# A change to a kernel

A Trainium2 kernel in raw Bass. Each change is traced through the code before it is run; then its result is given, and at the end why.

## The inputs

From the reference program:

~~~python
kernel_name = 'mk_adj_preln_d4_adj_r2_af1c97'
~~~

The reference program's inputs, by name, type and shape:

~~~text
x: float32 [1354, 256]
adj: float32 [1354, 1354]
L0_gnn_weight: float32 [256, 256]
L0_gnn_learnable_diag_1: float32 [256]
L0_gnn_bias: float32 [256]
L1_gnn_W_sa: float32 [256, 256]
L1_gnn_a_sa: float32 [1, 512]
L1_gnn_W_gcnb: float32 [256, 256]
L1_gnn_b_gcnb: float32 [256]
L1_gnn_Wa: float32 [1, 512]
L1_gnn_ba: float32 [1]
L1_gnn_Wb: float32 [1, 512]
L1_gnn_bb: float32 [1]
L2_gnn_W_stack: float32 [2, 256, 512]
L3_gnn_W1: float32 [256, 64]
L3_gnn_W2: float32 [64, 64]
L3_gnn_W3: float32 [256, 64]
L3_gnn_U1: float32 [2, 256, 256]
L3_gnn_U2: float32 [2, 256, 256]
L3_gnn_U3: float32 [2, 256, 256]
L3_gnn_gamma: float32 [256]
L3_gnn_beta: float32 [256]
~~~

## The kernel

This version passes the check below. Parts that the changes do not touch are left out, as marked.

~~~python
from contextlib import ExitStack
import concourse.bass as bass
from concourse import mybir
F32 = mybir.dt.float32
F32R = mybir.dt.float32r
U32 = mybir.dt.uint32
ALU = mybir.AluOpType
ACT = mybir.ActivationFunctionType
AX = mybir.AxisListType
P = 128
N = 1354
NT = -(-N // P)
NP = NT * P
D = 256
KB = D // P
BANK = 512
CHUNKS = [(c, min(BANK, N - c)) for c in range(0, N, BANK)]
# ... lines 18 to 21 left out
PIECES = [(0, 4), (4, 8), (8, NT)]
BASE_BITS = 0x38000000
TOP_BIT = 26
# ... lines 25 to 30 stand in the diff
STR = {name: NT * k for k, name in enumerate(["L2a", "L2b", "A0", "A1"])}
GAL1A = [GA["L1b"] + 2 * t + 2 for t in range(NT)]
GAL1B = [GA["L1b"] + 2 * t + 1 for t in range(NT)]
SCO = {name: NT * k for k, name in enumerate(["L2a", "L2b", "A0", "A1"])}
MSK = {name: NT * k for k, name in enumerate(["L1a", "L2a", "L2b"])}
KEEP = {name: NT * k for k, name in enumerate(["A0", "A1"])}
WPREP = {name: k + 1 for k, name in enumerate(["L0", "L1", "L1r", "L2a", "L2b", "L3q", "L3a"])}
NORM = {name: k + 1 for k, name in enumerate(["L0", "L1", "L2", "L3", "end"])}
def wait(eng, sem, value):
    if isinstance(value, int) and value <= 0:
        return
    eng.wait_ge(sem, value)
def pipeline(eng, *steps, peel=3, first=0, ring=2):
    def turn(t, place, static):
        for lag, step in steps:
            if static and not 0 <= t - lag < NT:
                continue
            step(t - lag, (place - lag) % ring)
    for t in range(first, peel):
        turn(t, t % ring, True)
    if peel < NT:
        assert (NT - peel) % ring == 0
        with eng.Fori(peel, NT - ring + 1, ring) as t:
            for k in range(ring):
                turn(t + k, (peel + k) % ring, False)
    for t in range(NT, NT + max(lag for lag, _ in steps)):
        turn(t, t % ring, True)
# ... lines 58 to 65 left out
def build(nc, x, adjT, w0, d0, b0, w_sa, a_sa, w_gc, b_gc, wa, ba, wb, bb, w_l2, w1, w2, w3, u1, u2, u3, gamma,
          beta, out):
    with ExitStack() as ctx:
        def sb(name, shape, dt=F32, at=ctx):
            return at.enter_context(nc.sbuf_tensor(name, shape, dt))
        def sem(name):
            return ctx.enter_context(nc.semaphore(name))
        X = sb("x_rows", [P, NT, D])
# ... lines 74 to 78 left out
        with ExitStack() as whole:
            FG = sb("feat_fb", [P, NT, 2 * D], F32, whole)
# ... lines 81 to 83 left out
        with ExitStack() as whole:
            L1S = sb("e_strip", [P, 2, NP], F32, whole)
            ADJ = sb("adj_strip", [P, 2, NT, P], F32, whole)
        with ExitStack() as whole:
            UT = sb("u_turned_fb", [P, 2, 4 * KB, P], F32, whole)
        SH = sb("strip_hi_buf", [P, 2, NT, P], F32R)
        SL = sb("strip_lo_buf", [P, 2, NT, P], F32R)
        TMP = sb("tmp", [P, NP])
        with ExitStack() as whole:
            UW = sb("u_weights", [P, KB, 4 * D], F32, whole)
        WH = sb("w_hi_buf", [P, KB, 520], F32R)
        WL = sb("w_lo_buf", [P, KB, 520], F32R)
# ... lines 96 to 102 stand in the diff
        var = sb("var_eps", [P, NT])
        std = sb("std", [P, NT])
# ... lines 105 to 108 left out
        cut, mass, bits, cand, keep, zkept, rkept, target = (small[:, 7 + k, :] for k in range(8))
        den, rden, ra = (small[:, 15 + k, :] for k in range(3))
        nudged, relu_sum, sign_sum, upper, below, above, strict, ties, qlim, short, over, acc, open_, tied, bad = (
# ... lines 112 to 115 left out
        flags = sb("flags", [P, 3])
        real = sb("real_row", [P, 1])
        flag_i = sb("flag_int", [1, 3], U32)
# ... lines 119 to 126 left out
        strip = TMP[:, :].rearrange("p (j i) -> p j i", j=NT)
# ... lines 128 to 146 left out
        with ExitStack() as scope:
            E = sb("e_rows", [P, NT, N], F32, scope)
# ... lines 149 to 151 left out
            with ExitStack() as s5:
                EQ = sb("is_tie", [P, NT, N], mybir.dt.uint8, s5)
# ... lines 154 to 164 left out
        kept_t = [TMP[:, :], ET2[:, :]]
        SC = ctx.enter_context(nc.psum_tensor("scores", [P, 3 * BANK], F32))
        TP = ctx.enter_context(nc.psum_tensor("turned_ps", [P, 3 * BANK], F32))
# ... lines 168 to 184 left out
        projected = sem("projected")
        proj_hi, proj_read = sem("proj_hi"), sem("proj_read")
        strip_hi, strip_lo = sem("strip_hi"), sem("strip_lo")
        gathered, gather_read = sem("gathered"), sem("gather_read")
# ... lines 189 to 193 left out
        ld_u, ld_strip = sem("ld_u"), [sem(f"ld_strip_{b}") for b in range(2)]
        s_gathered, s_scaled, y_from_h = sem("s_gathered"), sem("s_scaled"), sem("y_from_h")
        t_gathered, t_scaled, t_turned, t_copied, t_product, t_done, flag_read = (sem(n) for n in (
            "t_gathered", "t_scaled", "t_turned", "t_copied", "t_product", "t_done", "flag_read"))
        cand_ready, act_step = sem("cand_ready"), sem("act_step")
        flag_ready, flag_sum = sem("flag_ready"), sem("flag_sum")
        general = {name: sem(f"general_{name}") for name in KEEP}
# ... lines 201 to 209 left out
        def w_rows(w):
            return w.rearrange("(k p) n -> p k n", p=P)
        def jrows(tile):
            return tile[:, 0:NP].rearrange("p (j i) -> p j i", j=NT)
# ... lines 214 to 223 left out
            return [(c, n, pbank[r // 2][1 + k][:, 0:2 * n].rearrange("p (k i) -> p k i", k=2),
                     slice(2 * k, 2 * k + 2)) for k in range(banks if n else 0)]
# ... lines 226 to 232 stand in the diff
        t_z, flag_out = TP[:, 2 * BANK:2 * BANK + D], TP[0:1, 2 * BANK + D:2 * BANK + D + 3]
        def cols(t):
            return bass.ds(t * P, P)
        @block.sync
        def _(sp):
            for k, (t0, t1) in enumerate(PIECES):
                sp.dma_start(X[:, t0:t1, :],
                             x[t0 * P:t1 * P, :].rearrange("(t p) d -> p t d", p=P)).then_inc(ld_x[k], 16)
            sp.dma_start(d1[:, :], d0.rearrange("(k p) -> p k", p=P), allow_slow_non_contiguous=True).then_inc(ld_small, 16)
            sp.dma_start(bcast[:, :], b0.rearrange("(a n) -> a n", a=1).broadcast_to([P, D])).then_inc(ld_small, 16)
            sp.dma_start(raw[:, :, 0:D], w_rows(w0)).then_inc(ld_w, 16)
            for t in range(NT):
                sp.dma_start(AT[:, t, :], adjT[t * P:(t + 1) * P, :]).then_inc(ld_adj, 16)
            sp.dma_start(abc[:, :], a_sa.broadcast_to([P, 2 * D])).then_inc(ld_l1, 16)
            sp.dma_start(bgc[:, :], b_gc.rearrange("(a n) -> a n", a=1).broadcast_to([P, D])).then_inc(ld_l1, 16)
            sp.dma_start(bab[:, 0:1], ba.rearrange("(a n) -> a n", a=1).broadcast_to([P, 1])).then_inc(ld_l1, 16)
            sp.dma_start(bab[:, 1:2], bb.rearrange("(a n) -> a n", a=1).broadcast_to([P, 1])).then_inc(ld_l1, 16)
            sp.wait_ge(turned, PJ["L0"] + NT)
            sp.dma_start(raw[:, :, 0:D], w_rows(w_gc)).then_inc(ld_w, 16)
            sp.dma_start(raw[:, :, D + 6:D + 6 + D], w_rows(w_sa)).then_inc(ld_w, 16)
            for c, (w, half) in enumerate([(wa, 0), (wb, 0), (wa, 1), (wb, 1)]):
                sp.dma_start(raw[:, :, D + c:D + c + 1],
                             w[0:1, half * D:(half + 1) * D].rearrange("a (k p) -> p k a", p=P),
                             allow_slow_non_contiguous=True).then_inc(ld_w, 16)
            sp.wait_ge(turned, PJ["L1"] + NT)
            sp.dma_start(raw[:, :, 0:64], w_rows(w1)).then_inc(ld_w, 16)
            sp.dma_start(raw[0:64, 0, 64:128], w2).then_inc(ld_w, 16)
            sp.wait_ge(w12_m, 1)
            sp.dma_start(raw[:, :, 0:2 * D], w_rows(w_l2[0])).then_inc(ld_w, 16)
            sp.wait_ge(strip_lo, STR["L2a"] + NT)
            sp.wait_ge(strip_hi, STR["L2a"] + NT)
            sp.dma_start(raw[:, :, 0:2 * D], w_rows(w_l2[1])).then_inc(ld_w, 16)
            sp.wait_ge(strip_lo, STR["L2b"] + NT)
            sp.wait_ge(strip_hi, STR["L2b"] + NT)
            sp.dma_start(raw[:, :, 128:192], w_rows(w3)).then_inc(ld_w, 16)
# ... lines 268 to 288 stand in the diff
                sp.dma_start(out[t0 * P:full * P, :].rearrange("(t p) d -> p t d", p=P),
                             Y[:, t0:full, :]).then_inc(stored, 16)
            sp.dma_start(out[full * P:N, :], Y[0:N - full * P, full, :]).then_inc(stored, 16)
            sp.wait_ge(stored, 16 * (len(PIECES) + 1))
        LD = {}
        n = 0
        for name, count in (("L0", 1), ("L1", 6), ("L1r", 2), ("L2a", 1), ("L2b", 1), ("L3q", 1), ("L3a", 2)):
# ... lines 296 to 298 left out
        def _(pool):
            pool.memset(ident[:, :], 0.0).then_inc(consts, 1)
            pool.memset(onezero[:, :, :], 0.0).then_inc(consts, 1)
# ... lines 302 to 304 left out
            pool.memset(onezero[:, :, 0:1], 1.0).then_inc(consts, 1)
            pool.memset(same_tile[:, :, 1:9], 1.0).then_inc(consts, 1)
# ... lines 307 to 319 stand in the diff
                    pool.tensor_copy(dst_hi(b), src_hi[:, 0:kb, cols(t)])
                    pool.tensor_copy(dst_lo(b), src_lo[:, 0:kb, cols(t)]).then_inc(q_staged, 1)
                return step
            def q_l2(s0):
                return stage_q(s0, KB, TH, TL, lambda b: QH[:, b, :, :], lambda b: QL[:, b, :, :])
            def q_a(s0):
                return stage_q(s0, 1, TQH, TQL, lambda b: AQH[:, b:b + 1, :], lambda b: AQL[:, b:b + 1, :])
# ... lines 327 to 333 stand in the diff
                pipeline(pool, (0, q_a(SCO[name])))
                if name == "A0":
                    pool.wait_ge(h_rows, 2 * NT)
                    pool.tensor_copy(Y[:, :, :], H[:, :, :]).then_inc(y_from_h, 1)
                    pool.wait_ge(ld_late, 32)
                    pool.tensor_tensor(X[:, :, :], X[:, :, :], bet[:, :].rearrange("p (a d) -> p a d", a=1).broadcast_to(
                        [P, NT, D]), ALU.add).then_inc(x_beta, 1)
        @block.scalar
        def _(act):
            def split_w(name, dst, src):
                act.wait_ge(raw_ready, WPREP[name])
                act.activation(dst, src, ACT.Copy).then_inc(w_hi, 1)
# ... lines 346 to 350 left out
                def step(t, r):
                    wait(act, turned, p0 + t - 3)
                    act.activation(rows_in[:, r:r + 1, :], X[:, bass.ds(t, 1), :], ACT.Relu,
                                   bias=nmr[:, bass.ds(t, 1)], scale=rstd[:, bass.ds(t, 1)]).then_inc(staged, 1)
                return step
            def stage_copy(p0, src):
                def step(t, r):
                    wait(act, turned, p0 + t - 3)
                    act.activation(rows_in[:, r:r + 1, :], src[:, bass.ds(t, 1), :], ACT.Copy).then_inc(staged, 1)
                return step
            def turn(p0):
                def step(t, r):
                    wait(act, turned, p0 + t + 1)
                    wait(act, projected, p0 + t - 2 - r % 2)
                    act.activation(hT_H[:, :, r, :], turned_bank(r % 2), ACT.Copy).then_inc(turn_hi, 1)
                return step
            def evac(p0, *parts):
                def step(t, r):
                    wait(act, projected, p0 + t + 1)
                    ins = None
                    for part in parts:
                        done = part(t, r)
                        ins = ins if done is None else done
                    ins.then_inc(proj_hi, 1)
# ... lines 375 to 392 left out
                def step(t, b):
                    wait(act, masked, MSK[name] + t + 1)
                    wait(act, gathered, GA[name] + t - 1)
                    act.activation(SH[:, b, :, :], jrows(src[b]), ACT.Copy).then_inc(strip_hi, 1)
                return step
            def exp_l2(s0):
                def step(t, b):
                    wait(act, maxed, s0 + t + 1)
                    wait(act, strip_turned, s0 + t - 1)
                    act.activation(expt[b][:, 0:N], SC[:, 0:N], ACT.Exp, bias=nmax[:, bass.ds(t, 1)],
                                   accum_out=zsum[:, bass.ds(t, 1)]).then_inc(exped, 1)
# ... lines 404 to 466 left out
            act.wait_ge(gathered, GA["L2b"] + NT)
            act.wait_ge(gather_read, GA["L2b"] + NT)
# ... lines 469 to 474 left out
            def exp_a(s0):
                def step(t, b):
                    wait(act, maxed, s0 + t + 1)
                    act.activation(E[:, bass.ds(t, 1), :], [SC, TP][b][:, 0:N], ACT.Exp, bias=nmax[:, bass.ds(t, 1)],
                                   accum_out=zsum[:, bass.ds(t, 1)]).then_inc(exped, 1)
                return step
            def coarse(name):
                out2 = UA[:, :, :].rearrange("p t d -> p (t d)")
                before = COARSE_BITS["A0"] if name == "A1" else 0
                with act.Fori(0, COARSE_BITS[name], 1) as i:
                    act.wait_ge(cand_ready, i + (before + 1))
                    for k in range(2 * ACT_TILES):
# ... lines 487 to 489 left out
                        act.activation(out2[:, (k % 2) * N:(k % 2 + 1) * N], E[:, t, :],
                                       [ACT.Relu, ACT.Sign][k % 2], bias=nudged[:, t:t + 1],
                                       accum_out=[relu_sum, sign_sum][k % 2][:, t:t + 1]).then_inc(act_step, 1)
            def strip_of_turned(name):
                def step(t, b):
                    wait(act, strip_turned, SCO[name] + t + 1)
                    wait(act, gathered, GA[name] + t - 1)
                    act.activation(ADJ[:, b, :, :], turned_a[b], ACT.Copy).then_inc(strip_hi, 1)
                return step
            def scale_s(t):
                act.wait_ge(s_gathered, min(t + 2 - t % 2, NT))
                act.activation(FG[:, t, 0:D], s_half(t), ACT.Copy, scale=rrow[:, t:t + 1])
                act.activation(FG[:, t, D:2 * D], s_half(t), ACT.Copy, scale=rcol[:, t:t + 1]).then_inc(s_scaled, 1)
            def scale_t(t):
                act.wait_ge(t_gathered, t + 1)
                if t >= 2:
                    act.wait_ge(t_turned, t - 1)
                act.activation(UR[:, t % 2, 0:D], t_bank(t)[:, 0:D], ACT.Copy, scale=rrow[:, t:t + 1])
                act.activation(UR[:, t % 2, D:2 * D], t_bank(t)[:, D:2 * D], ACT.Copy,
                               scale=rcol[:, t:t + 1]).then_inc(t_scaled, 1)
            def copy_t(t):
                act.wait_ge(t_turned, t + 1)
                if t >= 2:
                    act.wait_ge(t_product, t - 1)
                for b in range(2):
                    ins = act.activation(UT[:, t % 2, 2 * KB * b:2 * KB * (b + 1), :],
                                         OUT[b][:, :].rearrange("p (k i) -> p k i", k=2 * KB), ACT.Copy)
                ins.then_inc(t_copied, 1)
# ... lines 518 to 527 stand in the diff
            act.wait_ge(gather_read, GA["A0"] + NT)
            act.wait_ge(w_lo, WPREP["L3a"])
            project_rows(
                PJ["L3a"], stage_copy(PJ["L3a"], UA), copy_part(lambda t: H[:, bass.ds(t, 1), :], 0, D, D),
# ... lines 532 to 543 stand in the diff
            act.activation(std[:, :], var[:, :], ACT.Sqrt).then_inc(std_ready, 1)
            act.wait_ge(norm_ready, NORM["end"])
# ... lines 546 to 550 left out
        def _(pe):
            def turn(p0):
                def step(t, r):
                    b = r % 2
                    wait(pe, staged, p0 + t + 1)
                    wait(pe, turn_hi, p0 + t - 1)
                    wait(pe, turn_lo, p0 + t - 1)
                    for k in range(KB):
                        ins = pe.transpose(TP[:, BANK * b + k * P:BANK * b + (k + 1) * P],
                                           rows_in[:, r, k * P:(k + 1) * P], ident[:, :])
                    ins.then_inc(turned, 1)
# ... lines 562 to 584 left out
            def project(p0, body):
                def step(t, r):
                    wait(pe, turn_lo, p0 + t + 1)
                    wait(pe, turn_hi, p0 + t + 1)
                    body(t, r).then_inc(projected, 1)
# ... lines 590 to 600 left out
                def step(t, b):
                    wait(pe, strip_hi, STR[name] + t + 1)
                    wait(pe, strip_lo, STR[name] + t + 1)
                    wait(pe, gather_read, GA[name] + t - 1)
                    for c0, fh, fl, n in groups:
                        for m, (left, right) in enumerate([(SH, fh), (SL, fh), (SH, fl)]):
                            for j in range(NT):
                                ins = pe.matmul(OUT[b][:, c0:c0 + n], left[:, b, j, :], right[:, j, 0:n],
                                                start=(m == 0 and j == 0), stop=(m == 2 and j == NT - 1))
                    ins.then_inc(gathered, 1)
# ... lines 611 to 632 left out
                def step(t, b):
                    wait(pe, strip_hi, STR[name] + t + 1)
                    wait(pe, gather_read, GA[name] + t - 1)
                    for j in range(NT):
                        ins = pe.matmul(OUT[b][:, 0:D], ADJ[:, b, j, :], H[:, j, :], start=(j == 0), stop=(j == NT - 1))
                    ins.then_inc(gathered, 1)
                return step
            def scores_l2(s0):
                def step(t, b):
                    wait(pe, q_staged, s0 + t + 1)
                    wait(pe, exped, s0 + t)
                    for c, n in CHUNKS:
                        for m, (q, k2) in enumerate([(QH, TH), (QL, TH), (QH, TL)]):
                            for k in range(KB):
                                ins = pe.matmul(SC[:, c:c + n], q[:, b, k, :], k2[:, KB + k, c:c + n],
                                                start=(m == 0 and k == 0), stop=(m == 2 and k == KB - 1))
                    ins.then_inc(scored, 1)
                return step
            def turn_l2(s0, m0):
                def step(t, b):
                    wait(pe, exped, s0 + t + 1)
                    wait(pe, masked, m0 + t)
                    for j in range(NT):
                        ins = pe.transpose(TP[:, j * P:(j + 1) * P], expt[b][:, j * P:(j + 1) * P], ident[:, :])
                    ins.then_inc(strip_turned, 1)
                return step
            def scores_a(s0):
                def step(t, b):
                    wait(pe, q_staged, s0 + t + 1)
                    wait(pe, exped, s0 + t - 1)
                    for c, n in CHUNKS:
                        for m, (q, k2) in enumerate([(AQH, TQH), (AQL, TQH), (AQH, TQL)]):
                            ins = pe.matmul([SC, TP][b][:, c:c + n], q[:, b, :], k2[:, 1, c:c + n], start=(m == 0),
                                            stop=(m == 2))
                    ins.then_inc(scored, 1)
                return step
            def turn_a(name):
                def step(t, b):
                    wait(pe, kept, KEEP[name] + t + 1)
                    wait(pe, strip_hi, STR[name] + t - 1)
                    for j in range(NT):
                        ins = pe.transpose(turned_a[b][:, j, :], kept_t[b][:, j * P:(j + 1) * P], ident[:, :])
                    ins.then_inc(strip_turned, 1)
# ... lines 676 to 688 left out
            pe.wait_ge(gather_read, GA["L0"] + NT)
# ... lines 690 to 718 left out
            for name in ("L2a", "L2b"):
                pe.wait_ge(w_lo, WPREP[name])
                pe.wait_ge(w12_d, 1)
                pe.wait_ge(gather_read, GA[name])
                pe.wait_ge(masked, MSK[name])
                if name != "L2a":
                    pe.wait_ge(exped, SCO[name])
# ... lines 726 to 728 left out
                pipeline(pe, (0, scores_l2(SCO[name])), (1, turn_l2(SCO[name], MSK[name])), (2, gather(name, one)))
            def gather_s(t):
                pe.wait_ge(ld_strip[t % 2], 16 * (t // 2 + 1))
                for j in range(NT):
# ... lines 733 to 743 stand in the diff
                if t >= 1:
                    pe.wait_ge(t_copied, t)
                for b, rows in enumerate([FG[:, t, :], UR[:, t % 2, :]]):
                    for k in range(2 * KB):
                        ins = pe.transpose(OUT[b][:, k * P:(k + 1) * P], rows[:, k * P:(k + 1) * P], ident[:, :])
                ins.then_inc(t_turned, 1)
            def project_t(t):
                pe.wait_ge(t_copied, t + 1)
                if t >= 1:
                    pe.wait_ge(t_done, t)
                for c in range(4):
                    for k in range(KB):
                        pe.matmul(t_z, UT[:, t % 2, KB * c + k, :], UW[:, k, c * D:(c + 1) * D],
# ... lines 757 to 765 stand in the diff
                blocks_read(PJ["L3a"], t, r)
                turned_blocks(t, r, VQH, VQL, 2)
# ... lines 768 to 774 left out
            for name, pj in (("A0", "L3q"), ("A1", "L3a")):
                pe.wait_ge(proj_read, PJ[pj] + NT)
                pe.wait_ge(proj_hi, PJ[pj] + NT)
                pipeline(pe, (0, scores_a(SCO[name])))
                pe.wait_ge(exped, SCO[name] + NT)
                if name == "A0":
                    pe.wait_ge(h_rows, 2 * NT)
# ... lines 782 to 801 stand in the diff
                    raised(name, 1)
                pipeline(pe, (0, turn_a(name)), (1, gather_whole(name)))
                if name == "A0":
                    pe.wait_ge(w_lo, WPREP["L3a"])
                    pe.wait_ge(gather_read, GA["A0"] + NT)
                    project_rows(PJ["L3a"], proj_l3a)
        @block.vector
        def _(dve):
            seq = [0]
            def then(ins):
                seq[0] += 1
                ins.then_inc(dve_seq, 1)
                dve.wait_ge(dve_seq, seq[0])
            base = {}
            def chain(s, per_tile):
# ... lines 817 to 824 left out
            def norm_stats(name):
# ... lines 826 to 831 left out
                dve.scalar_tensor_tensor(out=nmr[:, :], in0=mv[:, :, 0], scalar=-1.0, in1=rstd[:, :], op0=ALU.mult,
                                         op1=ALU.mult).then_inc(norm_ready, 1)
            def split_w(name, dst, src, hi):
                dve.wait_ge(w_hi, WPREP[name])
                dve.tensor_tensor(dst, src, hi.bitcast(F32), ALU.subtract).then_inc(w_lo, 1)
            def turn(p0):
                def step(t, r):
                    wait(dve, turn_hi, p0 + t + 1)
                    wait(dve, projected, p0 + t - 2 - r % 2)
                    dve.tensor_tensor(hT_L[:, :, r, :], turned_bank(r % 2), hT_H[:, :, r, :].bitcast(F32),
                                      ALU.subtract).then_inc(turn_lo, 1)
                return step
            tick_at = [-1]
            def tick():
                tick_at[0] += 1
                return dve.memset(ticks[:, tick_at[0]:tick_at[0] + 1], 0.0)
            def mark(s):
                tick().then_inc(s, 1)
            def evac(p0, body):
                def step(t, r):
                    wait(dve, projected, p0 + t + 1)
                    wait(dve, proj_hi, p0 + t + 1)
                    body(t, r).then_inc(proj_read, 1)
# ... lines 855 to 862 left out
            def lo(dst, src, hi):
                return dve.tensor_tensor(dst, src, hi.bitcast(F32), ALU.subtract)
            def read(g0, body):
                def step(t, b):
                    wait(dve, gathered, g0 + t + 1)
                    body(t, b).then_inc(gather_read, 1)
                return step
# ... lines 870 to 945 left out
            def read_l1a(t):
# ... lines 947 to 954 left out
                dve.scalar_tensor_tensor(out=U1B[:, t, :], in0=OUT[1][:, 0:D], scalar=ra[:, t:t + 1],
                                         in1=U1B[:, t, :], op0=ALU.mult, op1=ALU.add).then_inc(gather_read, 1)
            def add_piece(k):
                t0, t1 = PIECES[k]
# ... lines 959 to 986 left out
            for name in ("L2a", "L2b"):
                last = name == "L2b"
                if last:
                    dve.wait_ge(gather_read, GA["L2a"] + NT)
                    dve.wait_ge(ld_w, LD["L2b"])
                    mark(raw_ready)
                    split_w("L2b", WL[:, :, 0:2 * D], raw[:, :, 0:2 * D], WH[:, :, 0:2 * D])
                def evac_l2(t, r):
                    ins = lo(row(FL, t), pbank[r % 2][0][:, 0:D], row(FH, t))
# ... lines 996 to 998 left out
                def top(t, b):
                    wait(dve, scored, SCO[name] + t + 1)
                    dve.tensor_reduce(one(nmax, t), SC[:, 0:N], AX.X, ALU.max, negate=True).then_inc(maxed, 1)
                def mask(t, b):
                    wait(dve, strip_turned, SCO[name] + t + 1)
# ... lines 1004 to 1009 stand in the diff
                    link2(t, 1, dve.reciprocal(one(rz, t), one(zsum, t)))
                    link2(t, 2, dve.scalar_tensor_tensor(out=vrow[:, :], in0=OUT[b][:, 0:D], scalar=one(rz, t),
                                                         in1=row(H, t), op0=ALU.mult, op1=ALU.add))
                    ins = dve.scalar_tensor_tensor(out=row(H, t), in0=vrow[:, :], scalar=SLOPE, in1=vrow[:, :],
                                                   op0=ALU.mult, op1=ALU.max)
                    if last:
                        link2(t, 3, ins)
# ... lines 1017 to 1023 stand in the diff
            dve.memset(raw[:, :, 64:128], 0.0)
            dve.memset(raw[:, :, 192:256], 0.0).then_inc(raw_ready, 1)
# ... lines 1026 to 1032 left out
            for name in ("A0", "A1"):
                def top_a(t, b):
                    wait(dve, scored, SCO[name] + t + 1)
                    dve.tensor_reduce(one(nmax, t), [SC, TP][b][:, 0:N], AX.X, ALU.max, negate=True).then_inc(maxed, 1)
                pipeline(dve, (0, top_a))
                dve.wait_ge(exped, SCO[name] + NT)
# ... lines 1039 to 1043 left out
                def search(s, turns, base, own):
                    dve.memset(cut.bitcast(U32), BASE_BITS).then_inc(s, 1)
# ... lines 1046 to 1048 left out
                    def search_turn(i):
                        done = [0]
# ... lines 1051 to 1058 left out
                        if own < NT:
                            dve.tensor_scalar(nudged, cand, -(1.0 - 2.0 ** -20), None,
                                              ALU.mult).then_inc(cand_ready, 1)
# ... lines 1062 to 1070 left out
                        if own < NT:
                            dve.wait_ge(act_step, i * (2 * ACT_TILES) + ((n * COARSE_BITS["A0"] + 1) * 2 * ACT_TILES))
# ... lines 1073 to 1100 left out
                def look_below(s, base):
                    def below_upper(t):
                        if t >= 2:
                            dve.wait_ge(s, base + 2 * t - 1)
                        dve.scalar_tensor_tensor(out=kept_t[t % 2][:, 0:N], in0=E[:, t, :], scalar=upper[:, t:t + 1],
                                                 in1=E[:, t, :], op0=ALU.is_lt, op1=ALU.mult,
                                                 accum_out=below[:, t:t + 1]).then_inc(s, 1)
                    below_upper(0)
                    for t in range(NT):
# ... lines 1110 to 1112 left out
                        dve.max(t8[:, t, :], kept_t[t % 2][:, 0:N]).then_inc(s, 1)
                    done = [base + 2 * NT]
                    dve.wait_ge(s, done[0])
                    def next_step(ins, steps=1):
                        done[0] += steps
                        ins.then_inc(s, 1)
                        dve.wait_ge(s, done[0])
# ... lines 1120 to 1122 left out
                    dve.tensor_reduce(over, m8, AX.X, ALU.add).then_inc(s, 1)
# ... lines 1124 to 1128 left out
                    dve.tensor_reduce(acc, m8, AX.X, ALU.add).then_inc(s, 1)
                    next_step(dve.tensor_tensor(short, m8[:, :, 7], over, ALU.add), 2)
                    next_step(dve.tensor_tensor(acc, acc, short, ALU.add))
                    next_step(dve.tensor_single_scalar(short, acc, 8.0, ALU.is_gt))
                    next_step(dve.tensor_tensor(over, in9[:, :, 0], target, ALU.is_ge))
                    return done[0]
                def mass_above(s, base, dst):
                    dve.tensor_tensor(m8, t8, wide(upper, 8), ALU.is_gt).then_inc(s, 1)
                    dve.wait_ge(s, base + 1)
                    dve.tensor_tensor(m8, m8, t8, ALU.mult).then_inc(s, 1)
                    dve.wait_ge(s, base + 2)
                    dve.tensor_reduce(dst, m8, AX.X, ALU.add).then_inc(s, 1)
                    dve.wait_ge(s, base + 3)
# ... lines 1142 to 1163 stand in the diff
                    m3 = mass_above(m, m2, above)
                    m4 = m3 + 5
                    for k, ins in enumerate([
                            lambda: dve.tensor_tensor(strict, strict, above, ALU.subtract),
                            lambda: dve.tensor_tensor(strict, strict, over, ALU.mult),
                            lambda: dve.tensor_tensor(strict, strict, above, ALU.add),
                            lambda: dve.tensor_tensor(tied, short, over, ALU.max),
                            lambda: dve.tensor_tensor(tied, tied, open_, ALU.mult)], 1):
                        ins().then_inc(m, 1)
                        dve.wait_ge(m, m3 + k)
                    for t in range(NT):
                        dve.tensor_scalar(EQ[:, t, :], E[:, t, :], upper[:, t:t + 1], 0.0, ALU.is_equal, ALU.add,
                                          accum_out=ties[:, t:t + 1]).then_inc(m, 1)
                    dve.wait_ge(m, m4 + NT)
                    m5 = m4 + NT
                    for k, (dst, left, right, op) in enumerate([
                            (acc, upper, ties, ALU.mult), (acc, acc, strict, ALU.add), (acc, acc, target, ALU.is_lt),
# ... lines 1181 to 1202 stand in the diff
                    dve.tensor_scalar(tied, tied, -2.0 * N, 2.0 * N + 1.0, ALU.mult, ALU.add).then_inc(s, 1)
                    dve.wait_ge(s, 3)
                    dve.tensor_tensor(qlim, qlim, acc, ALU.mult).then_inc(s, 1)
# ... lines 1206 to 1212 stand in the diff
                                           ALU.max).then_inc(s, 1)
                    dve.wait_ge(s, 5 + 3 * t + 1)
                    dve.scalar_tensor_tensor(out=tie_row[1], in0=tie_row[0], scalar=qlim[:, t:t + 1],
                                             in1=EQ[:, t, :], op0=ALU.is_ge, op1=ALU.mult).then_inc(s, 1)
                    dve.wait_ge(s, 5 + 3 * t + 2)
                    dve.scalar_tensor_tensor(out=E[:, t, :], in0=tie_row[1], scalar=-2.0, in1=E[:, t, :],
                                             op0=ALU.mult, op1=ALU.add).then_inc(s, 1)
                    dve.wait_ge(s, 5 + 3 * t + 3)
                def keep_e(t, b):
                    wait(dve, strip_turned, SCO[name] + t - 1)
# ... lines 1223 to 1230 stand in the diff
                    wait(dve, kept, KEEP[name] + t + 1)
                    link_a(t, 1, dve.reciprocal(one(rkept, t), one(zkept, t)))
                    if name == "A0":
                        return dve.tensor_scalar(row(UA, t), OUT[b][:, 0:D], one(rkept, t), None, ALU.mult)
                    link_y(t, 1, dve.scalar_tensor_tensor(out=row(Y, t), in0=OUT[b][:, 0:D], scalar=one(rkept, t),
                                                          in1=row(Y, t), op0=ALU.mult, op1=ALU.add))
                    return stat(t, Y)
# ... lines 1238 to 1247 stand in the diff
                    dve.wait_ge(ld_w, LD["L3a"])
                    mark(raw_ready)
# ... lines 1250 to 1258 left out
            for t0, t1 in PIECES:
                dve.wait_ge(fin_a, t1)
# ... lines 1261 to 1263 left out
                dve.tensor_tensor(Y[:, t0:t1, :], Y[:, t0:t1, :], X[:, t0:t1, :], ALU.add).then_inc(fin, 1)
# ... lines 1265 to 1288 left out
~~~

## The check

Each version is built for the chip and then run in the instruction-level simulator with its race detector on. The run must end, and the outputs must be finite and agree with the reference within bounds. A version can fail by a data race, a semaphore race, a deadlock, NaN or inf, wrong values, a read of memory that it has not written, or a refusal by the build. The simulator fills memory that was never written with NaN and refuses most reads of bytes that still belong to an earlier tile. The race detector takes semaphore waits and drains, with what follows from them, as order. Queue order serves between TensorE's matmuls and transposes, except in the row-tile case below; on another engine it does not order a compute instruction's write after an earlier compute instruction's read, whatever the distance. It also counts as data races, when nothing orders them, two engines on one PSUM bank and 32-partition quadrant, reads included; two matmuls from different row tiles of one tiling mode into one bank and quadrant; and two Pool instructions in which different Q7 cores both read or both write the same 16 partitions, the cores being counted from each operand's start partition. A wait on an engine's compute instruction covers its earlier compute instructions. Most reads of SBUF or PSUM bytes last written under another tensor's name are refused, padding included.

## Change 1, to the kernel above

~~~diff
--- before.py
+++ after.py
@@ -25,6 +25,8 @@
 SEARCH_BITS = 27
 COARSE_BITS = {"A0": 5, "A1": 8}
 ACT_TILES = 4
+T_BANKS = 5
+T_FIRST = 2
 DVE_TILES = NT - ACT_TILES
 PJ = {name: NT * k for k, name in enumerate(["L0", "L1", "L2a", "L2b", "L3q", "L3a"])}
 GA = {name: NT * k for k, name in enumerate(["L0", "L1b", "L1a", "L2a", "L2b", "A0", "A1"])}
@@ -96,7 +98,7 @@
         W12 = sb("w12", [P, KB, 64])
         ident = sb("ident", [P, P])
         onezero = sb("onezero", [P, NT, 2])
-        ticks = sb("ticks", [P, 40])
+        ticks = sb("ticks", [P, 48])
         bcast = sb("bcast", [P, D])
         stats = sb("stats", [P, NT, 6])
         mv = sb("mean_var", [P, NT, 2])
@@ -226,7 +228,6 @@
         def s_half(t):
             bank = pbank[0][t // 2] if t < 6 else TP[:, (t // 2 - 3) * BANK:(t // 2 - 2) * BANK]
             return bank[:, (t % 2) * D:(t % 2 + 1) * D]
-        T_BANKS = 5
         def t_bank(t):
             k = t % T_BANKS
             return [SC, TP][k // 3][:, (k % 3) * BANK:(k % 3 + 1) * BANK]
@@ -268,21 +269,27 @@
             sp.wait_ge(gather_read, GA["L2b"] + NT)
             sp.dma_start(gam[:, :], gamma.rearrange("(a n) -> a n", a=1).broadcast_to([P, D])).then_inc(ld_late, 16)
             sp.dma_start(bet[:, :], beta.rearrange("(a n) -> a n", a=1).broadcast_to([P, D])).then_inc(ld_late, 16)
-            def adj_strips(read):
-                for t in range(NT):
-                    if t >= 2:
-                        sp.wait_ge(read, t - 1)
-                    sp.dma_start(ADJ[:, t % 2, :, :], adjT[:, t * P:(t + 1) * P].rearrange("(j p) i -> p j i", p=P)
-                                 ).then_inc(ld_strip[t % 2], 16)
+            def adj_strips(read, tiles, place):
+                for t in tiles:
+                    for chain, tile in read(t):
+                        sp.wait_ge(chain, tile)
+                    sp.dma_start(ADJ[:, place(t) % 2, :, :],
+                                 adjT[:, t * P:(t + 1) * P].rearrange("(j p) i -> p j i", p=P)
+                                 ).then_inc(ld_strip[place(t) % 2], 16)
+            def u_weights():
+                for c, u in enumerate([u1[0], u2[0], u1[1], u2[1]]):
+                    sp.dma_start(UW[:, :, c * D:(c + 1) * D], w_rows(u)).then_inc(ld_u, 16)
+            sp.wait_ge(projected, PJ["L2b"] + NT)
+            u_weights()
             sp.wait_ge(projected, PJ["L3q"] + NT)
-            adj_strips(s_gathered)
+            adj_strips(lambda t: [(s_gathered, t - 1)] if t >= 2 else [], range(NT), lambda t: t)
+            adj_strips(lambda t: [(s_gathered, NT - 1 + t)], range(T_FIRST), lambda t: NT + t)
             sp.wait_ge(strip_turned, SCO["A0"] + NT)
             sp.dma_start(raw[:, :, 0:D], w_rows(u3[0])).then_inc(ld_w, 16)
             sp.dma_start(raw[:, :, D:2 * D], w_rows(u3[1])).then_inc(ld_w, 16)
             sp.wait_ge(projected, PJ["L3a"] + NT)
-            for c, u in enumerate([u1[0], u2[0], u1[1], u2[1]]):
-                sp.dma_start(UW[:, :, c * D:(c + 1) * D], w_rows(u)).then_inc(ld_u, 16)
-            adj_strips(t_gathered)
+            u_weights()
+            adj_strips(lambda t: [(t_gathered, t - 1)] if t >= T_FIRST + 2 else [], range(T_FIRST, NT), lambda t: NT + t)
             for k, (t0, t1) in enumerate(PIECES):
                 sp.wait_ge(fin, k + 1)
                 full = min(t1, N // P)
@@ -307,13 +314,6 @@
             pool.memset(same_tile[:, :, 0:1], 0.0).then_inc(consts, 1)
             pool.affine_select(out=real[:, :], in_=onezero[:, 0, 1:2], compare_op=ALU.is_ge, fill=1.0,
                                base=-(N - (NT - 1) * P), pattern=[[0, 1]], channel_multiplier=1).then_inc(consts, 1)
-            def lo_of_tmp(name, src):
-                def step(t, b):
-                    wait(pool, strip_hi, STR[name] + t + 1)
-                    wait(pool, gathered, GA[name] + t - 1)
-                    pool.tensor_tensor(SL[:, b, :, :], jrows(src[b]), SH[:, b, :, :].bitcast(F32),
-                                       ALU.subtract).then_inc(strip_lo, 1)
-                return step
             def stage_q(s0, kb, src_hi, src_lo, dst_hi, dst_lo):
                 def step(t, b):
                     wait(pool, scored, s0 + t - 1)
@@ -327,7 +327,7 @@
             for name in ("L2a", "L2b"):
                 pool.wait_ge(proj_read, PJ[name] + NT)
                 pool.wait_ge(proj_hi, PJ[name] + NT)
-                pipeline(pool, (0, q_l2(SCO[name])), (2, lo_of_tmp(name, [TMP, TMP])))
+                pipeline(pool, (0, q_l2(SCO[name])))
             for name, pj in (("A0", "L3q"), ("A1", "L3a")):
                 pool.wait_ge(proj_read, PJ[pj] + NT)
                 pool.wait_ge(proj_hi, PJ[pj] + NT)
@@ -518,10 +518,18 @@
             def out_t(t):
                 act.wait_ge(t_product, t + 1)
                 act.activation(Y[:, t, :], t_z, ACT.Copy).then_inc(t_done, 1)
+            def finish_t(t0, t1):
+                scale_t(t0)
+                for t in range(t0, t1):
+                    if t + 1 < t1:
+                        scale_t(t + 1)
+                    copy_t(t)
+                    out_t(t)
             pipeline(act, (0, exp_a(SCO["A0"])))
             coarse("A0")
             for t in range(NT):
                 scale_s(t)
+            finish_t(0, T_FIRST)
             act.wait_ge(projected, PJ["L3q"] + NT)
             pipeline(act, (0, strip_of_turned("A0")))
             split_w("L3a", WH[:, :, 0:2 * D], raw[:, :, 0:2 * D])
@@ -532,12 +540,7 @@
                 turned_part(lambda c, n: TQH[:, :, bass.ds(c, n)], 1))
             pipeline(act, (0, exp_a(SCO["A1"])))
             coarse("A1")
-            scale_t(0)
-            for t in range(NT):
-                if t + 1 < NT:
-                    scale_t(t + 1)
-                copy_t(t)
-                out_t(t)
+            finish_t(T_FIRST, NT)
             act.wait_ge(projected, PJ["L3a"] + NT)
             pipeline(act, (0, strip_of_turned("A1")))
             act.wait_ge(var_ready, NORM["end"])
@@ -733,11 +736,11 @@
                     pe.matmul(s_half(t), ADJ[:, t % 2, j, :], H[:, j, :], start=(j == 0), stop=False)
                 pe.matmul(s_half(t), ident[:, :], H[:, t, :], start=False, stop=True).then_inc(s_gathered, 1)
             def gather_t(t):
-                pe.wait_ge(ld_strip[t % 2], 16 * ([NT - NT // 2, NT // 2][t % 2] + t // 2 + 1))
+                pe.wait_ge(ld_strip[(NT + t) % 2], 16 * ((NT + t) // 2 + 1))
                 if t >= T_BANKS:
                     pe.wait_ge(t_scaled, t - T_BANKS + 1)
                 for j in range(NT):
-                    pe.matmul(t_bank(t), ADJ[:, t % 2, j, :], FG[:, j, :], start=(j == 0), stop=False)
+                    pe.matmul(t_bank(t), ADJ[:, (NT + t) % 2, j, :], FG[:, j, :], start=(j == 0), stop=False)
                 pe.matmul(t_bank(t), ident[:, :], FG[:, t, :], start=False, stop=True).then_inc(t_gathered, 1)
             def turn_t(t):
                 pe.wait_ge(t_scaled, t + 1)
@@ -757,9 +760,8 @@
                                   start=(c == 0 and k == 0), stop=False)
                 pe.matmul(t_z, ident[:, :], Y[:, t, :], start=False, stop=True).then_inc(t_product, 1)
             def raised(name, k):
-                c0, c1 = [(0, 1), (1, 3)][k]
                 pe.wait_ge(flag_ready, 2 * (name == "A1") + k + 1)
-                pe.matmul(flag_out[:, c0:c1], onezero[:, 0, 0:1], flags[:, c0:c1], start=True,
+                pe.matmul(flag_out[:, k:k + 1], onezero[:, 0, 0:1], flags[:, k:k + 1], start=True,
                           stop=True).then_inc(flag_sum, 1)
                 pe.wait_ge(flag_read, 2 * (name == "A1") + k + 1)
             def proj_l3a(t, r):
@@ -782,20 +784,29 @@
                     for t in range(NT):
                         gather_s(t)
                     pe.wait_ge(s_scaled, NT)
+                    for t in range(T_FIRST):
+                        gather_t(t)
+                    pe.wait_ge(ld_u, 16 * 4)
+                    pe.wait_ge(y_from_h, 1)
+                    for t in range(T_FIRST):
+                        turn_t(t)
+                    for t in range(T_FIRST):
+                        project_t(t)
+                    pe.wait_ge(t_done, T_FIRST)
                     raised(name, 0)
                     raised(name, 1)
                 else:
-                    pe.wait_ge(ld_u, 16 * 4)
-                    for t in range(T_BANKS):
+                    pe.wait_ge(ld_u, 16 * 8)
+                    for t in range(T_FIRST, T_FIRST + T_BANKS):
                         gather_t(t)
-                    turn_t(0)
-                    for t in range(NT):
+                    turn_t(T_FIRST)
+                    for t in range(T_FIRST, NT):
                         if t + T_BANKS < NT:
                             gather_t(t + T_BANKS)
                         if t + 1 < NT:
                             turn_t(t + 1)
                         project_t(t)
-                        if t == 3:
+                        if t == T_FIRST + 1:
                             pe.wait_ge(t_done, t + 1)
                             raised(name, 0)
                     pe.wait_ge(t_done, NT)
@@ -1004,6 +1015,10 @@
                     wait(dve, strip_hi, STR[name] + t)
                     wait(dve, strip_lo, STR[name] + t)
                     dve.tensor_tensor(strip, TPS, AT[:, :, cols(t)], ALU.mult).then_inc(masked, 1)
+                def lo_masked(t, b):
+                    wait(dve, strip_hi, STR[name] + t + 1)
+                    wait(dve, gathered, GA[name] + t - 1)
+                    lo(SL[:, b, :, :], strip, SH[:, b, :, :]).then_inc(strip_lo, 1)
                 link2 = chain(dve_tail, 4 if last else 2)
                 def read_l2(t, b):
                     wait(dve, exped, SCO[name] + t + 1)
@@ -1017,7 +1032,7 @@
                         link2(t, 4, dve.tensor_tensor(row(X, t), row(X, t), row(H, t), ALU.add))
                         ins = stat(t, X)
                     return ins
-                pipeline(dve, (0, top), (1, mask), (2, read(GA[name], read_l2)))
+                pipeline(dve, (0, top), (1, mask), (1, lo_masked), (2, read(GA[name], read_l2)))
             dve.wait_ge(gather_read, GA["L2b"] + NT)
             dve.wait_ge(ld_w, LD["L3q"])
             dve.tensor_copy(raw[:, :, 0:64], W12[:, :, :])
@@ -1142,22 +1157,20 @@
                     dve.tensor_tensor(dst, dst, in9[:, :, 0], ALU.add).then_inc(s, 1)
                     dve.wait_ge(s, base + 4)
                     return base + 4
-                def raise_flags(k, *rows):
-                    for c, flag in enumerate(rows, k):
-                        then(dve.tensor_tensor(flag[:, NT - 1:], flag[:, NT - 1:], real[:, :], ALU.mult))
-                        then(dve.tensor_reduce(flags[:, c:c + 1], flag, AX.X, ALU.max))
+                def raised_flag(k, flag, done):
+                    done(dve.tensor_tensor(flag[:, NT - 1:], flag[:, NT - 1:], real[:, :], ALU.mult))
+                    done(dve.tensor_reduce(flags[:, k:k + 1], flag, AX.X, ALU.max))
                     mark(flag_ready)
-                    m = len(rows)
-                    dve.wait_ge(flag_sum, 2 * n + min(k, 1) + 1)
-                    dve.tensor_copy(flag_i[:, k:k + m], flag_out[:, k:k + m]).then_inc(flag_read, 1)
-                    dve.wait_ge(flag_read, 2 * n + min(k, 1) + 1)
-                    return [dve.value_load(flag_i[0:1, c:c + 1], min_val=0, max_val=P) for c in range(k, k + m)]
-                then(dve.memset(tied, 0.0))
-                then(dve.memset(bad, 0.0))
+                    dve.wait_ge(flag_sum, 2 * n + k + 1)
+                    dve.tensor_copy(flag_i[:, k:k + 1], flag_out[:, k:k + 1]).then_inc(flag_read, 1)
+                    dve.wait_ge(flag_read, 2 * n + k + 1)
+                    return dve.value_load(flag_i[0:1, k:k + 1], min_val=0, max_val=P)
+                if n == 0:
+                    then(dve.memset(flags[:, :], 0.0))
                 seq[0] = look_below(dve_seq, seq[0])
                 then(dve.tensor_tensor(open_, short, over, ALU.max))
-                (unsettled,) = raise_flags(0, open_)
-                with dve.If(unsettled >= 1):
+                unsettled = raised_flag(0, open_, then)
+                def settle_ties():
                     m = second_look[name]
                     m1 = mass_above(m, 0, strict)
                     m2 = look_below(m, m1)
@@ -1181,22 +1194,27 @@
                             (bad, strict, target, ALU.is_ge), (bad, bad, acc, ALU.max), (bad, bad, tied, ALU.mult)], 1):
                         dve.tensor_tensor(dst, left, right, op).then_inc(m, 1)
                         dve.wait_ge(m, m5 + k)
-                any_bad, any_tied = raise_flags(1, bad, tied)
-                with dve.If(any_bad >= 1):
-                    g = general[name]
-                    b1 = search(g, SEARCH_BITS, 0, NT)
-                    for t in range(NT):
-                        if t >= 2:
-                            dve.wait_ge(g, b1 + t - 1)
-                        dve.scalar_tensor_tensor(out=kept_t[t % 2][:, 0:N], in0=E[:, t, :], scalar=cut[:, t:t + 1],
-                                                 in1=E[:, t, :], op0=ALU.is_gt, op1=ALU.mult,
-                                                 accum_out=strict[:, t:t + 1]).then_inc(g, 1)
-                    for t in range(NT):
-                        dve.tensor_scalar(EQ[:, t, :], E[:, t, :], cut[:, t:t + 1], None, ALU.is_equal).then_inc(g, 1)
-                    dve.tensor_copy(upper, cut).then_inc(g, 1)
-                    dve.memset(tied, 1.0).then_inc(g, 1)
-                    dve.wait_ge(g, b1 + 2 * NT + 2)
-                with dve.If(any_tied >= 1):
+                    m6 = [m5 + 6]
+                    def step(ins):
+                        m6[0] += 1
+                        ins.then_inc(m, 1)
+                        dve.wait_ge(m, m6[0])
+                    any_bad = raised_flag(1, bad, step)
+                    with dve.If(any_bad >= 1):
+                        g = general[name]
+                        b1 = search(g, SEARCH_BITS, 0, NT)
+                        for t in range(NT):
+                            if t >= 2:
+                                dve.wait_ge(g, b1 + t - 1)
+                            dve.scalar_tensor_tensor(out=kept_t[t % 2][:, 0:N], in0=E[:, t, :], scalar=cut[:, t:t + 1],
+                                                     in1=E[:, t, :], op0=ALU.is_gt, op1=ALU.mult,
+                                                     accum_out=strict[:, t:t + 1]).then_inc(g, 1)
+                        for t in range(NT):
+                            dve.tensor_scalar(EQ[:, t, :], E[:, t, :], cut[:, t:t + 1], None,
+                                              ALU.is_equal).then_inc(g, 1)
+                        dve.tensor_copy(upper, cut).then_inc(g, 1)
+                        dve.memset(tied, 1.0).then_inc(g, 1)
+                        dve.wait_ge(g, b1 + 2 * NT + 2)
                     s = tie_step[name]
                     dve.reciprocal(acc, upper).then_inc(s, 1)
                     dve.tensor_tensor(qlim, target, strict, ALU.subtract).then_inc(s, 1)
@@ -1206,7 +1224,6 @@
                     dve.wait_ge(s, 4)
                     dve.tensor_tensor(qlim, qlim, tied, ALU.add).then_inc(s, 1)
                     dve.wait_ge(s, 5)
-                then(tick())
                 def drop_ties(t):
                     s = tie_step[name]
                     dve.tensor_tensor_scan(tie_row[0], EQ[:, t, :], EQ[:, t, :], 0.0, ALU.add,
@@ -1223,8 +1240,6 @@
                     dve.scalar_tensor_tensor(out=kept_t[b][:, 0:N], in0=E[:, bass.ds(t, 1), :], scalar=one(upper, t),
                                              in1=E[:, bass.ds(t, 1), :], op0=ALU.is_ge, op1=ALU.mult,
                                              accum_out=one(zkept, t)).then_inc(kept, 1)
-                if name == "A1":
-                    dve.wait_ge(t_done, NT)
                 link_a = chain(dve_tail, 1)
                 link_y = chain(dve_mid, 1) if name == "A1" else None
                 def read_a(t, b):
@@ -1238,10 +1253,15 @@
                 def keep_untied(t, b):
                     drop_ties(t)
                     keep_e(t, b)
-                with dve.If(any_tied >= 1):
+                with dve.If(unsettled < 1):
+                    mark(flag_ready)
+                    mark(flag_read)
+                    dve.wait_ge(t_done, T_FIRST if name == "A0" else NT)
+                    pipeline(dve, (0, keep_e), (2, read(GA[name], read_a)), peel=NT)
+                with dve.If(unsettled >= 1):
+                    settle_ties()
+                    dve.wait_ge(t_done, T_FIRST if name == "A0" else NT)
                     pipeline(dve, (0, keep_untied), (2, read(GA[name], read_a)), peel=NT)
-                with dve.If(any_tied < 1):
-                    pipeline(dve, (0, keep_e), (2, read(GA[name], read_a)), peel=NT)
                 dve.wait_ge(gather_read, GA[name] + NT)
                 if name == "A0":
                     dve.wait_ge(y_from_h, 1)
~~~

### Trace

1. Hunks in order.
- Constants T_BANKS=5 and T_FIRST=2. `ticks` grows 40 to 48 columns.
- SP: `adj_strips` is parameterised, strips for t=0,1 move up into A0, and UW is loaded twice (`ld_u`, `ld_strip`).
- Pool: `lo_of_tmp` is removed, and with it its waits on `strip_hi` and `gathered`.
- ACT: `finish_t(0,2)` in A0, `finish_t(2,11)` in A1.
- PE: slot parity of ADJ is (11+t)%2, two tiles are done in A0, flags are single columns.
- DVE: `lo_masked` is added (TMP, SH, SL, `strip_lo`). Flags are raised one at a time, tie and general branches nest under `unsettled`, and `then(tick())` and the memsets of `tied` and `bad` go.

2. ADJ slots. NT=11. `gather_s(10)` uses slot 0 and `gather_s(9)` slot 1. Strip t=0 has place 11, slot 1, and waits `s_gathered`>=10, so gather_s(9) is finished. Strip t=1 has place 12, slot 0, and waits >=11. Slot 1 saw places 1,3,5,7,9; place 11 is the sixth, 96 = 16*(11//2+1). Slot 0 saw six; place 12 is the seventh, 112. In A1, place 13 is the seventh on slot 1 (112), and place 14 the eighth on slot 0 (128). t=4 has place 15 and waits `t_gathered`>=3, which is gather_t(2) at place 13. The last, t=10, has place 21 and waits 9, gather_t(8) at place 19. Only one load is in flight per semaphore, as the Trainium skill's DMA page asks.

3. ADJ against ACT. `strip_of_turned("A0")` writes ADJ after `finish_t(0, T_FIRST)`, whose `scale_t(1)` waits `t_gathered`>=2. The next DMA into ADJ follows `projected` L3a+11, itself behind `gather_read` A0+11. Both directions are ordered.

4. Does the early UW load destroy weights? UW is 2*1024*4 = 8192 bytes. WH and WL follow in the same place at 4160 each, 8320 together. The load waits `projected` L2b+11, and L3q weights are split later. Where do those go? The destination is left out, but `proj_l3a` reads `turned_blocks(t, r, VQH, VQL, 2)` after `split_w("L3a", WH[:, :, 0:2 * D], ...)`. WH has only 8 columns outside that range, so query weights that survive there are not in WH. L2b is therefore the last reader before UW. The L3a split on ACT follows `out_t(1)`, which waits `t_product`>=2, so UW reads are over. The second load waits `projected` L3a+11 and PE waits 128. This closes, with the L3q destination inferred from later use.

5. UT. It is 8192 bytes, where L1S and then SH begin (11264 each); ADJ lies over SL. The A0 gather uses ADJ and H, never SH, and the last SH reader before it is the L3q projection, through `hT_H`. UT is free in A0. UR's placement is left out; its A0 use cannot be checked against every neighbour.

6. A0 order between PE and ACT. PE: gather 0,1, turn 0, turn 1, project 0, project 1. ACT: scale 0, scale 1, copy 0, out 0, copy 1, out 1. turn_t(1) waits `t_copied`>=1, which copy 0 gives after `t_turned`=1. out 0 waits `t_product`>=1, which comes after turn 1. project_t(1) waits `t_copied`>=2 and `t_done`>=1. No cycle. Y is copied by Pool before `pe.wait_ge(y_from_h, 1)`, and ACT overwrites Y only after the product.

7. PSUM banks. In A0 tiles 0,1 use SC banks 0,1, after `exped` and `s_scaled`=11. `t_z` in TP bank 2 follows the read of s_half(10). `raised` uses the same bank after `t_done`>=2; ACT is then idle on it. In A1 gather_t(2..6) takes k=2,3,4,0,1; waits for t=5,6 are `t_scaled`>=1,2, already met, and `exped` frees the banks. gather_t(7) reuses k=2 behind `t_scaled`>=3. At t=3 PE waits `t_done`>=4 before the flag matmul and blocks until DVE has read. ACT may meanwhile read other banks only.

8. `finish_t(2,11)`: scale_t(2) waits `t_turned`>=1, UR slot 0 read by turn_t(0). copy_t(2) waits `t_product`>=1. turn_t(2) waits `t_copied`>=2. The final turn has no scale beyond t=10. Counts continue correctly.

9. `lo_masked`, data. mask(t) writes TMP; ACT waits `masked` and reads TMP into SH; lo(t) waits `strip_hi` t+1, so the DVE write-to-read order comes through ACT. mask(t+1) waits `strip_lo` t+1, covering lo's TMP read before the overwrite. SL is reused behind `gathered` t-1. For L2b, t=0: mask waits `strip_lo`>=11, complete from L2a. All operands are SBUF with partition 0 starts.

10. `lo_masked`, deadlock? DVE turn T runs top(T), mask(T-1), lo(T-1), read(T-2). lo(T-1) needs ACT's hi(T-1). If ACT runs hi at lag 1, it comes after exp(T), fed by top(T): at T=1, top(1), mask(0), hi(0), lo(0) proceed. T=5 and the tail T=11 are the same. If ACT ran hi at lag 2, hi(T-1) would follow exp(T+1), which needs top(T+1) behind lo(T-1): a cycle. The ACT pipeline line is left out. The printed PE order is satisfied: gather(T-3) sits in PE turn T-1, before scores(T). This place stays open and is not a demonstrated failure.

11. Flags. DVE raises `flag_ready` 1, awaits `flag_sum` 1, raises `flag_read` 1. The settled branch marks both to 2; the unsettled branch also gives one each. PE always does two matmuls, so A1 starts at 3 either way. Column 1 of `flags` is written by the memset at n==0, before the mark. In the settled branch nobody reads the second sum. A1's rewrite of column 1 comes after `flag_sum`>=3, hence after PE's A0 read of it. No unwritten read or race.

12. Nested branch. The list has six operations, so m6 starts at m5+6, and `step` adds two. `tied` and `bad` are both written in `settle_ties` before reading; EQ is filled for all 11 tiles. Untied rows get 2N+1 added to qlim, as in mixed cases earlier. No `then` runs inside either branch, so `seq` stays true. The removed tick leaves qlim ordered by `dve.wait_ge(s, 5)`, and kept_t by look_below's waits, or in the general branch by `dve.wait_ge(g, b1 + 2 * NT + 2)`. In A0, `t_done`>=2 is reached without DVE's branch. Marks rise by two net, within 48.

13. Weighing. The riskiest printed new access is UW over WH and WL, closed by `sp.wait_ge(projected, PJ["L2b"] + NT)` and ACT's `t_product` wait. The leading residual is a hang from the unseen ACT lag, then a race on UR's unseen neighbours. The printed lines show no fault, so a pass is forecast.

Verdict before the run: it passes the check (chance of passing: 70 in 100).

### Result

The version passed the check. It also gave the right result on a Trainium2 chip.

## Why change 1 passed

A near version read memory that it had not written, or went out of bounds:

~~~text
RuntimeError: Attempt to read data for sbuf tensor flags (id: 39) accessed memory that's uninitialized
~~~

From that version to this one:

~~~diff
--- before.py
+++ after.py
@@ -1166,4 +1166,6 @@
                     dve.wait_ge(flag_read, 2 * n + k + 1)
                     return dve.value_load(flag_i[0:1, k:k + 1], min_val=0, max_val=P)
+                if n == 0:
+                    then(dve.memset(flags[:, :], 0.0))
                 seq[0] = look_below(dve_seq, seq[0])
                 then(dve.tensor_tensor(open_, short, over, ALU.max))
~~~

A settled A0 makes this easy to break. The branch `with dve.If(unsettled < 1)` computes no second flag; for the flags it only runs `mark(flag_ready)` and `mark(flag_read)`. PE cannot see the branch and still calls `raised(name, 1)`, whose matmul takes `flags[:, k:k + 1]` with k=1. Before the change `raise_flags(1, bad, tied)` wrote columns 1 and 2 on every path. Now column 1 gets a value only inside `settle_ties()`.

`then(dve.memset(flags[:, :], 0.0))` at `n == 0` fills it first. It stands before both marks on the vector queue, and `then` waits for its completion, so PE's `flag_ready` wait of 2 covers it. In A1 the column still holds that zero or the A0 flag. The stale sum harms nothing, since only the unsettled path reads the second sum.

The near version lacks exactly this memset. Its message names `flags` as uninitialized; the reader is likely the A0 matmul on column 1, though the message names no instruction. The deciding rule, from the check's text and the message, is that most reads of unwritten memory, a plain matmul's among them, are refused even where the result goes unused.

The trace in hindsight. The forecast was right. Step 11 decided it: it named the column 1 matmul on both paths, the count of 2 that `flag_ready` reaches on either path, and the memset before the mark. Step 13 ranked UW as the riskier access, yet the near version broke on `flags`. 

Steps resting on left-out lines: 4 (where the L3q weights go), 5 (where UR lies), 10 (the lag of ACT's strip step). The pass rules out the lag-2 cycle of step 10 and shows no race on UR or on the early UW load in that run. The unsettled and general branches are shown by no run unless the inputs reach them; their counts (six operations, then two steps) hold from the code.

To carry over. When a change moves the writes of an operand into one runtime branch while another engine still reads it on every path, check that something writes those bytes before the first read on the other path, even if the result is discarded.
